# A change to a kernel

A Trainium2 kernel in raw Bass. Each change is traced through the code before it is run; then its result is given, and at the end why.

## The inputs

From the reference program:

~~~python
kernel_name = 'mk_decoder_preln_d2_seqx_r8_85d0f6'
~~~

The reference program's inputs, by name, type and shape:

~~~text
x: float32 [4, 256, 256]
ctx_512: float32 [4, 256, 64]
mask_SxS2_bk1: bool [256, 256]
mask_BxS2_bf0: bool [4, 256]
L0_attn_Wq: float32 [3, 256, 256]
L0_attn_Wk: float32 [3, 256, 256]
L0_attn_Wv: float32 [3, 256, 256]
L0_attn_fc_w: float32 [256, 256]
L0_attn_fc_b: float32 [256]
L0_xattn_W_k: float32 [64, 64]
L0_xattn_b_k: float32 [64]
L0_xattn_ln_gamma: float32 [256]
L0_xattn_ln_beta: float32 [256]
L0_ffn_W_up: float32 [16, 448, 256]
L0_ffn_W_gate: float32 [16, 448, 256]
L0_ffn_W_down: float32 [16, 256, 448]
L0_ffn_gate_inp: float32 [16, 256]
L1_attn_Wq: float32 [256, 256]
L1_attn_Wk: float32 [256, 256]
L1_attn_Wv: float32 [256, 256]
L1_attn_Wb: float32 [256, 16]
L1_attn_bb: float32 [16]
L1_attn_Wo: float32 [256, 256]
L1_xattn_Wq: float32 [64, 64]
L1_xattn_bq: float32 [64]
L1_xattn_Wk: float32 [64, 64]
L1_xattn_bk: float32 [64]
L1_ffn_gate_w: float32 [256, 64]
L1_ffn_gate_proj: float32 [64, 256, 96]
L1_ffn_up_proj: float32 [64, 256, 96]
L1_ffn_down_proj: float32 [64, 96, 256]
~~~

## The kernel

This version passes the check below. Parts that the changes do not touch are left out, as marked.

~~~python
from contextlib import ExitStack
import numpy as np
import concourse.bass as bass
from concourse import mybir
F32 = mybir.dt.float32
F32R = mybir.dt.float32r
BF16 = mybir.dt.bfloat16
F16 = mybir.dt.float16
I32 = mybir.dt.int32
U8 = mybir.dt.uint8
ALU = mybir.AluOpType
ACT = mybir.ActivationFunctionType
AX = mybir.AxisListType
P = 128
B, S, C = 4, 256, 256
TOKENS = B * S
TILES = TOKENS // P
TPB = S // P
KC = C // P
# ... lines 20 to 46 left out
    def link(instruction):
        count[0] += 1
        instruction.then_inc(semaphore, 1)
        engine.wait_ge(semaphore, count[0])
# ... lines 51 to 55 left out
        link(dve.scalar_tensor_tensor(out=t, in0=out, scalar=-0.5, in1=out, op0=ALU.mult, op1=ALU.mult))
        link(dve.tensor_tensor(t, t, v, ALU.mult))
        link(dve.scalar_tensor_tensor(out=out, in0=t, scalar=1.5, in1=out, op0=ALU.add, op1=ALU.mult))
def split_matmul(pe, out, stationary, moving, start, stop):
    for n, (a, b) in enumerate(PASSES):
        last = pe.matmul(out, stationary[a], moving[b], start=start and n == 0, stop=stop and n == 2,
                         skip_group_check=True)
    return last
def prologue(nc, k, io, norm):
    sem = lambda name: stage_semaphore(nc, k, name)
    with ExitStack() as own:
        tmp = lambda name, shape, dt: own.enter_context(nc.sbuf_tensor(name, shape, dt))
# ... lines 68 to 79 left out
        KVT, KV, QX, KX, M_, G_ = range(6)
# ... lines 81 to 83 left out
        with nc.Block() as block:
# ... lines 85 to 103 left out
            def _(pe):
                pe.wait_ge(loaded_ctx, 16 * 7)
                pe.wait_ge(ones_set, 1)
                for n, (kind, i) in enumerate(jobs):
# ... lines 108 to 123 left out
                    else:
                        for e in range(KC):
                            for d in range(KC):
                                left = (wq if kind == M_ else wv)[:, i, d, e * P:(e + 1) * P]
                                right = wk[:, i, d, :] if kind == M_ else fct[:, d, :]
# ... lines 129 to 167 left out
def norm_tensors(nc, k, scope):
    k.norms += 1
    k.xn = scope.enter_context(nc.sbuf_tensor(f"xn_{k.norms}", [P, TILES, C], F32))
    k.xt = [scope.enter_context(nc.sbuf_tensor(f"xt{s}_{k.norms}", [P, KC, TOKENS], F32R)) for s in range(2)]
class LayerNorm:
    def __init__(self, nc, k, name):
        sem = lambda what: stage_semaphore(nc, k, f"{name}_{what}")
# ... lines 175 to 180 left out
        link = make_link(dve, self.step)
# ... lines 182 to 217 left out
        sem = lambda what: stage_semaphore(nc, k, f"{name}_{what}")
# ... lines 219 to 272 left out
    sem = lambda what: stage_semaphore(nc, k, f"a0_{what}")
    with ExitStack() as own:
        tmp = lambda name, shape, dt: own.enter_context(nc.sbuf_tensor(name, shape, dt))
# ... lines 276 to 414 left out
    sem = lambda what: stage_semaphore(nc, k, f"x0_{what}")
    with ExitStack() as own:
        tmp = lambda name, shape, dt: own.enter_context(nc.sbuf_tensor(name, shape, dt))
# ... lines 418 to 514 left out
        last = dve.max(r.top8[:, t, :], logits[:, t, 0:width])
# ... lines 516 to 523 left out
        last = dve.match_replace(chosen[:, t, :], r.top8[:, t, :], logits[:, t, :], -r.least)
# ... lines 525 to 535 left out
PAIRS = E0 // 2
# ... lines 537 to 545 left out
SLOTS = P
# ... lines 547 to 549 left out
ROW = C + E0
# ... lines 551 to 556 left out
class Experts0Tables:
    def __init__(self, nc, k, io, own):
        sem = lambda what: stage_semaphore(nc, k, f"e0_{what}")
        tmp = lambda name, shape, dt: own.enter_context(nc.sbuf_tensor(f"e0_{name}", shape, dt))
# ... lines 561 to 563 left out
        self.before = tmp("before", [P, P], BF16)
        self.ones = tmp("ones", [P, P], BF16)
        self.steps = tmp("steps", [P, TILES], F32)
# ... lines 567 to 577 left out
        self.rows = nc.dram_tensor("e0_rows", (TOKENS + SLOTS, ROW), F32, kind="Internal").ap()
        self.total = nc.dram_tensor("e0_total", (TOKENS + SLOTS, C), F32, kind="Internal").ap()
        self.gate_in, self.gate_split, self.routed = sem("gate_in"), sem("gate_split"), sem("routed")
        self.const_set, self.rows_out, self.total_out = sem("const_set"), sem("rows_out"), sem("total_out")
# ... lines 582 to 585 left out
    def fetch(self, sp, e):
        pair, j, ring = e // 2, e % 2, e % W0RING
        weights_in = self.weights_in[ring]
        for m in range(2):
            whole = self.sources[m][pair].rearrange("p (k n) -> p k n", k=KC)
            to = self.w[:, ring, m * KC * H0:(m + 1) * KC * H0].rearrange("p (k n) -> p k n", k=KC)
            full, rest = H0T * P * j, 2 * H0T * P + H0R * j
            sp.dma_start(to[:, :, 0:H0T * P], whole[:, :, full:full + H0T * P]).then_inc(weights_in, 16)
            sp.dma_start(to[:, :, H0T * P:H0], whole[:, :, rest:rest + H0R]).then_inc(weights_in, 16)
        down, at = self.sources[2][pair], 2 * KC * H0
        sp.dma_start(self.w[:, ring, at:at + H0T * C], down[:, H0T * C * j:H0T * C * (j + 1)]).then_inc(weights_in, 16)
        sp.dma_start(self.w[0:H0R, ring, at + H0T * C:], down[H0R * j:H0R * (j + 1), 2 * H0T * C:]).then_inc(weights_in, 16)
    def prepare(self, pool):
        const_set = self.const_set
        split_gate(pool, self, E0)
        pool.memset(self.before[:], 1.0).then_inc(const_set, 1)
        pool.memset(self.ones[:], 1.0).then_inc(const_set, 1)
        pool.memset(self.upto[:], 1.0).then_inc(const_set, 1)
        pool.memset(self.tokens[:], 1.0).then_inc(const_set, 1)
        pool.memset(self.past[:, :, 0:1], 1.0).then_inc(const_set, 1)
        pool.memset(self.zero[:], 0.0).then_inc(const_set, 1)
        pool.iota(self.steps[:], [[P, TILES]], base=0, channel_multiplier=0,
                  allow_small_or_imprecise_dtypes=True).then_inc(const_set, 1)
        pool.iota(self.index[:], [[1, BLOCKS0_PAD]], base=0, channel_multiplier=0,
                  allow_small_or_imprecise_dtypes=True).then_inc(const_set, 1)
        pool.iota(self.lanes[:], [[1, SLOTS]], base=0, channel_multiplier=0,
                  allow_small_or_imprecise_dtypes=True).then_inc(const_set, 1)
        pool.iota(self.lane_back[:], [[0, 1]], base=0, channel_multiplier=-1,
                  allow_small_or_imprecise_dtypes=True).then_inc(const_set, 1)
        pool.iota(self.lane_spare[:], [[0, 1]], base=TOKENS, channel_multiplier=1,
                  allow_small_or_imprecise_dtypes=True).then_inc(const_set, 1)
        pool.wait_ge(const_set, 11)
        pool.affine_select(out=self.before[:], in_=self.before[:], compare_op=ALU.is_gt, fill=0.0, base=0,
                           pattern=[[1, P]], channel_multiplier=-1).then_inc(const_set, 1)
        pool.affine_select(out=self.upto[:], in_=self.upto[:], compare_op=ALU.is_ge, fill=0.0, base=0,
                           pattern=[[1, E0], [-1, E0]], channel_multiplier=0).then_inc(const_set, 1)
        pool.iota(self.tokens[:, :, 0], [[P, TILES]], base=-TOKENS, channel_multiplier=1,
                  allow_small_or_imprecise_dtypes=True).then_inc(const_set, 1)
    def write_rows(self, sp, norm):
        k = self.k
        sp.wait_ge(self.const_set, 14)
        sp.dma_start(self.rows[TOKENS:TOKENS + SLOTS, :], self.zero[:]).then_inc(self.rows_out, 16)
        sp.dma_start(self.total[TOKENS:TOKENS + SLOTS, :], self.zero[:, 0:C]).then_inc(self.total_out, 16)
        sp.dma_start(self.total[0:TOKENS, :].rearrange("(t p) c -> p t c", p=P), k.x[:]).then_inc(self.total_out, 16)
        sp.wait_ge(norm.normed, TILES)
        sp.dma_start(self.rows[0:TOKENS, 0:C].rearrange("(t p) c -> p t c", p=P), k.xn[:]).then_inc(self.rows_out, 16)
        sp.wait_ge(self.rows_out, 16 * 2)
        sp.wait_ge(self.total_out, 16 * 2)
def experts0(nc, k, io, tables):
    sem = lambda what: stage_semaphore(nc, k, f"e0_{what}")
    with ExitStack() as own:
        tmp = lambda name, shape, dt: own.enter_context(nc.sbuf_tensor(f"e0_{name}", shape, dt))
        routed, w, weights_in = tables.routed, tables.w, tables.weights_in
# ... lines 639 to 678 left out
        with nc.Block() as block:
# ... lines 680 to 832 left out
            def _(dve):
# ... lines 834 to 850 left out
                link(dve.tensor_tensor(wt[:], ex[:], chosen[:], ALU.mult))
                link(dve.tensor_reduce(wsum[:], wt[:], AX.X, ALU.add))
                link(dve.reciprocal(wsum[:], wsum[:]))
                dve.tensor_tensor(wt[:], wt[:], wsum[:].rearrange("p (t a) -> p t a", a=1).broadcast_to([P, TILES, E0]),
                                  ALU.mult).then_inc(w_ready, 1)
                dve.wait_ge(ranked, 1)
                dve.wait_ge(tables.const_set, 14)
                counts = k.ps[:, 7, TILES * E0:(TILES + 1) * E0].rearrange("p (e o) -> p e o", o=1)
                link(dve.tensor_tensor(over[:], counts.broadcast_to([P, E0, TILES]),
                                       tables.steps[:].rearrange("p (o s) -> p o s", o=1).broadcast_to([P, E0, TILES]),
                                       ALU.is_gt))
                link(dve.tensor_reduce(needed[:], over[:], AX.X, ALU.add))
                link(dve.tensor_tensor(summand[:], needed[:].rearrange("p (o e) -> p o e", o=1).broadcast_to([P, E0, E0]),
                                       tables.upto[:], ALU.mult))
                link(dve.tensor_reduce(ends[:], summand[:], AX.X, ALU.add))
                link(dve.tensor_tensor(tables.past[:, :, 1:E0 + 1],
                                       tables.index[:].rearrange("p (b o) -> p b o", o=1).broadcast_to([P, BLOCKS0_PAD, E0]),
                                       ends[:].rearrange("p (o e) -> p o e", o=1).broadcast_to([P, BLOCKS0_PAD, E0]),
# ... lines 869 to 880 left out
                def places(b):
                    some = slice(b, b + CHUNK0)
# ... lines 883 to 897 left out
                def name(b):
# ... lines 899 to 902 left out
                    dve.tensor_tensor(ids[:, b:b + 1], id_back[:, 0:1], tables.lane_spare[:], ALU.add).then_inc(id_set, 1)
# ... lines 904 to 925 left out
HN, HD = 16, 16
# ... lines 927 to 932 stand in the diff
KK, QK = range(2)
def attention1(nc, k, io):
    sem = lambda what: stage_semaphore(nc, k, f"a1_{what}")
    with ExitStack() as own:
        tmp = lambda name, shape, dt: own.enter_context(nc.sbuf_tensor(f"a1_{name}", shape, dt))
# ... lines 938 to 948 stand in the diff
        step, pads, slot_high, slot_done = sem("step"), sem("pads"), sem("slot_high"), sem("slot_done")
        a_turned, scored, maxed, exped = sem("a_turned"), sem("scored"), sem("maxed"), sem("exped")
        a_out = sem("a_out")
        e_turned, et_out, s_ready, s_turn, s_out = (sem("e_turned"), sem("et_out"), sem("s_ready"), sem("s_turn"),
                                                    sem("s_out"))
# ... lines 954 to 960 stand in the diff
            sem("added"))
# ... lines 962 to 964 left out
        not_first = tmp("not_first", [P, TPB], F32)
        inv_pad = tmp("inv", [P, BLOCK + 1, BLOCK], F32)
        inv = inv_pad[:, 0:BLOCK, :]
        with ExitStack() as first:
            norm_tensors(nc, k, first)
            ft = lambda name, shape, dt: first.enter_context(nc.sbuf_tensor(f"a1_{name}", shape, dt))
            w32 = ft("w32", [P, KC, NW + VB], F32)
            w = [ft(f"w{s}", [P, KC, NW + VB], F32R) for s in range(2)]
            tables = ft("tables", [P, TPB, 2, HD], F32)
# ... lines 974 to 976 left out
            def fetch(sp, norm):
# ... lines 978 to 982 left out
                sp.dma_start(tables[:], io["rope"].rearrange("(t p) a d -> p t a d", p=P)).then_inc(w_in, 16)
                sp.dma_start(bb[:], io["a1_bb"].rearrange("(a n) -> a n", a=1).broadcast_to([P, HN])).then_inc(w_in, 16)
                sp.dma_start(wo[:], io["a1_wo"].rearrange("(k p) n -> p k n", p=P)).then_inc(w_in, 16)
            def prepare(pool):
                pool.memset(identb[:], 0.0).then_inc(const_set, 1)
                pool.memset(mask[KK][:], 0.0).then_inc(const_set, 1)
                pool.memset(mask[QK][:], 0.0).then_inc(const_set, 1)
                pool.memset(not_first[:], 1.0).then_inc(const_set, 1)
                pool.memset(inv, 0.0).then_inc(const_set, 1)
                pool.wait_ge(const_set, 5)
                pool.affine_select(out=identb[:], in_=identb[:], compare_op=ALU.not_equal, fill=1.0, base=0,
                                   pattern=[[-1, P]], channel_multiplier=1).then_inc(const_set, 1)
                for kind, op in ((KK, ALU.is_gt), (QK, ALU.is_ge)):
                    pool.affine_select(out=mask[kind][:], in_=mask[kind][:], compare_op=op, fill=MASKED, base=0,
                                       pattern=[[-1, P]], channel_multiplier=1).then_inc(const_set, 1)
                pool.affine_select(out=not_first[:], in_=not_first[:], compare_op=ALU.is_gt, fill=0.0, base=0,
                                   pattern=[[P, TPB]], channel_multiplier=1).then_inc(const_set, 1)
                pool.affine_select(out=inv, in_=inv, compare_op=ALU.not_equal, fill=1.0, base=0,
                                   pattern=[[1, BLOCK], [-1, BLOCK]], channel_multiplier=0).then_inc(const_set, 1)
                pool.wait_ge(w_in, 16 * 7)
                pool.tensor_tensor(w[0][:], w32[:], k.one[:].rearrange("p (a c) -> p a c", a=1)
                                   .broadcast_to([P, KC, NW + VB]), ALU.mult).then_inc(w_split, 1)
# ... lines 1005 to 1007 left out
            with nc.Block() as block:
# ... lines 1009 to 1028 left out
                def _(act):
                    for t in range(TILES):
# ... lines 1031 to 1033 left out
                        act.activation(beta[:, t, :], k.ps[:, 2 * (t % 4) + 1, HN * HD:VB], ACT.Copy).then_inc(v_out, 1)
                @block.vector
                def _(dve):
# ... lines 1037 to 1047 left out
                    dve.tensor_tensor(beta[:], beta[:], bb[:].rearrange("p (a h) -> p a h", a=1).broadcast_to([P, TILES, HN]),
# ... lines 1049 to 1053 left out
        rden = tmp("rden", [P, HN, TPB], F32)
        srow = tmp("srow", [P, B, HN, TPB], F32)
# ... lines 1056 to 1080 stand in the diff
        STEPS = [("D", r, r + 1) for r in range(1, HB)]
        STEPS += [("W", 0, 3), ("W", 3, 6), ("W", 6, 9), ("W", 9, 13), ("W", 13, 16)]
        STEPS += [("Y", 0, 6), ("Y", 6, 10), ("Y", 10, 13), ("Y", 13, 16)]
# ... lines 1084 to 1091 stand in the diff
            @block.gpsimd
            def _(pool):
                pool.memset(slots[:, :, :, 3 * HD:SLOT], 0.0).then_inc(pads, 1)
                pool.memset(u[:], 0.0).then_inc(u_zeroed, 1)
                def slots_low(b, t, type_):
                    pool.wait_ge(slot_high, 3 * (TPB * b + t) + type_ + 1)
                    at = 1 if type_ == RK else 2
                    pool.tensor_tensor(slots[:, type_, :, at * HD:(at + 1) * HD], qk[:, TPB * b + t, min(type_, 1), :, :],
                                       slots[:, type_, :, 0:HD], ALU.subtract).then_inc(slot_done, 1)
                def diagonal(b, n):
                    at, kind, head = pair_of(b, n)
                    pool.wait_ge(exped, at + 1)
                    if n == 0 and b >= 1:
                        pool.wait_ge(de_out, 16 * 4 * b)
                    for q in range(P // BLOCK):
# ... lines 1107 to 1113 stand in the diff
                        if b == 0:
                            slots_low(0, 0, type_)
# ... lines 1116 to 1119 left out
                    pool.wait_ge(blk_in, 16 * (b + 1))
                    pool.wait_ge(s_in, 16 * (b + 1))
                    pool.tensor_tensor(blk, blk, s_blk[:].rearrange("p (r o) -> p r o", o=1).broadcast_to([P, BLOCK, BLOCK]),
                                       ALU.mult).then_inc(scaled, 1)
                    if b + 1 < B:
                        for type_ in range(3):
# ... lines 1126 to 1155 stand in the diff
                    t, type_, part = f // 6, f // 2 % 3, f % 2
                    if f < 2:
# ... lines 1158 to 1167 left out
                def scores(b, n):
                    at, kind, head = pair_of(b, n)
# ... lines 1170 to 1174 left out
                    for i in range(2):
                        g, rows = (head + i) // 2, slice(SLOT * i, SLOT * i + 3 * HD)
                        bank = k.ps[:, 2 * (at % 2) + i, :]
                        pe.matmul(bank[:, 0:P], left[rows, g, 0:P], lt[RK][rows, g, 0:P], start=True, stop=False,
                                  skip_group_check=True)
                        pe.matmul(bank[:, P:E1COLS], left[rows, g, P:S], lt[RK][rows, g, 0:S], start=False, stop=False,
                                  skip_group_check=True)
                    for i in range(2):
                        bank = k.ps[:, 2 * (at % 2) + i, :]
                        for col in (0, 2 * P):
                            last = pe.matmul(bank[:, col:col + P], identb[:], mask[kind][:], start=False, stop=True,
                                             skip_group_check=True)
                    last.then_inc(scored, 1)
                def turn_e(b, n):
                    at, kind, head = pair_of(b, n)
                    pe.wait_ge(exped, at + 1)
                    for i in range(2):
# ... lines 1192 to 1196 left out
                        for g in range(3):
                            last = pe.transpose(k.ps[:, 4 + i, g * P:(g + 1) * P],
                                                e[:, at % 2, i, g * P:(g + 1) * P], k.ident[:])
                        last.then_inc(e_turned, 1)
                def turn_s(b):
# ... lines 1202 to 1253 stand in the diff
                        pe.wait_ge(u_out, 16 * (b + 1))
                        pe.wait_ge(et_out, 2 * PAIRS1 * (b + 1))
                        if b + 1 < B:
                            pe.wait_ge(s_out, b + 2)
                    a = et[QK][b % 2]
                    for h in heads:
                        rows = slice(2 * HD * (h % 8 // 2), 2 * HD * (h % 8 // 2 + 1))
# ... lines 1261 to 1281 left out
                pe.wait_ge(const_set, 10)
                for it in range(B + 2):
                    front, back, done = it, it - 1, it - 2
# ... lines 1285 to 1287 left out
                    for n in range(PAIRS1):
                        row = SOLVE[n] if 0 <= back < B and n in SOLVE else -1
# ... lines 1290 to 1292 left out
                            scores(front, n)
# ... lines 1294 to 1307 stand in the diff
                        if done >= 0 and n in ATTEND:
# ... lines 1309 to 1316 left out
            def _(act):
                def slots_high(b, t, type_):
# ... lines 1319 to 1322 left out
                    act.activation(out.bitcast(F32R), qk[:, TPB * b + t, min(type_, 1), :, :]
                                   .rearrange("p h (a d) -> p h a d", a=1).broadcast_to([P, HN, 2, HD]),
                                   ACT.Copy).then_inc(slot_high, 1)
                def exps(b, n):
                    at, kind, head = pair_of(b, n)
# ... lines 1328 to 1333 left out
                    for i in range(2):
                        bank = k.ps[:, 2 * (at % 2) + i, :]
                        for t, cols in ((0, slice(0, P)), (1, slice(P, E1COLS))):
                            last = act.activation(e[:, at % 2, i, cols], bank[:, cols], ACT.Exp,
                                                  bias=nmax[:, kind, head + i, t:t + 1],
                                                  accum_out=den[:, kind, b % 2, head + i, t:t + 1])
                    last.then_inc(exped, 1)
# ... lines 1341 to 1349 stand in the diff
                           .then_inc(et_out, 1)
                def out_slots(b, f):
# ... lines 1352 to 1355 left out
                    act.activation(lt[type_][:, 4 * part:4 * part + 4, t * P:(t + 1) * P],
# ... lines 1357 to 1367 stand in the diff
                    front, done = it, it - 2
# ... lines 1369 to 1373 left out
                    for n in range(PAIRS1):
                        if done >= 0 and n == OUT_DEN:
                            act.wait_ge(den_turned, done + 1)
# ... lines 1377 to 1384 stand in the diff
                            out_e(front, n - 1)
# ... lines 1386 to 1388 left out
                        if n == 10:
# ... lines 1390 to 1392 left out
                            act.activation(s_turned[:], k.ps[0:HN * TPB, 7, 0:P], ACT.Copy).then_inc(s_out, 1)
                    if front < B:
                        out_e(front, PAIRS1 - 1)
            @block.vector
# ... lines 1397 to 1402 stand in the diff
                    pair = k.ps[:, 2 * (at % 2):2 * (at % 2) + 2, :]
                    for t, cols in ((0, slice(0, P)), (1, slice(P, E1COLS))):
                        dve.tensor_reduce(nmax[:, kind, head:head + 2, t], pair[:, :, cols], AX.X, ALU.max, negate=True)\
                           .then_inc(maxed, 1)
                def factors(b):
                    dve.wait_ge(exped, PAIRS1 * b + HN // 2)
                    link(dve.reciprocal(rden[:], den[:, KK, b % 2, :, :]))
# ... lines 1410 to 1417 stand in the diff
                wt = prod[:, W_AT:W_AT + HB * HB].rearrange("p (c j) -> p c j", c=HB)
                def invert(b, steps):
                    for kind, a, z in steps:
# ... lines 1421 to 1425 left out
                        if kind == "D":
                            terms = prod[:, 0:2 * a * a].rearrange("p (g c j) -> p g c j", g=2, c=a)
                            left = inv_d[:, :, 0:a, 0:a]
                            right = l_d[:, :, a:a + 1, 0:a].broadcast_to([P, 2, a, a])
                            to, negate = inv_d[:, :, 0:a, a], True
                        elif kind == "W":
                            terms = prod[:, 0:n * HB * (HB - a)].rearrange("p (c j k) -> p c j k", c=n, j=HB)
                            left = inv[:, a:z, a:HB].rearrange("p c (o k) -> p c o k", o=1).broadcast_to([P, n, HB, HB - a])
                            right = blk[:, HB:BLOCK, a:HB].rearrange("p (o j) k -> p o j k", o=1)\
                                .broadcast_to([P, n, HB, HB - a])
                            to, negate = wt[:, a:z, :], False
                        else:
                            terms = prod[:, 0:HB * n * z].rearrange("p (c i j) -> p c i j", c=HB, i=n)
                            left = wt[:, :, 0:z].rearrange("p c (o j) -> p c o j", o=1).broadcast_to([P, HB, n, z])
                            right = inv[:, HB:HB + z, HB + a:HB + z].rearrange("p (o j) i -> p o i j", o=1)\
                                .broadcast_to([P, HB, n, z])
                            to, negate = inv[:, 0:HB, HB + a:HB + z], True
                        link(dve.tensor_tensor(terms, left, right, ALU.mult))
                        last = dve.tensor_reduce(to, terms, AX.X, ALU.add, negate=negate)
                        if (kind, z) == ("Y", HB):
                            last.then_inc(inverted, 1)
# ... lines 1447 to 1469 stand in the diff
                    dve.wait_ge(u_product, solved(b, s + 1, part))
                    pairs = slice(heads_of(b, part)[0] // 2, (heads_of(b, part)[-1] + 1) // 2)
                    dve.tensor_copy(u[rows, t, pairs, :].rearrange("p g (a d) -> p g a d", a=4)[:, :, 0:4:3, :],
                                    k.ps[rows, bank_of(part), 256:512].rearrange("p (g a d) -> p g a d", a=2, d=HD)[:, pairs, :, :])\
                       .then_inc(u_out, done_by(b))
                def invert_den(b):
                    link(dve.reciprocal(rden[:], den[:, QK, b % 2, :, :]))
                    if b >= 1:
                        dve.wait_ge(wo_product, b)
                    for t in range(TPB):
                        last = dve.tensor_copy(
                            ot[:, :, t * P:(t + 1) * P].rearrange("p c (h d) -> p c h d", h=8),
                            rden[:, :, t:t + 1].rearrange("p (c h) o -> p c h o", c=KC).broadcast_to([P, KC, 8, HD]))
                    last.then_inc(den_ready, 1)
                def weigh_o(b):
# ... lines 1485 to 1487 left out
                    dve.tensor_tensor(flat, k.ps[:, 7, :], flat, ALU.mult).then_inc(o_ready, 1)
# ... lines 1489 to 1492 left out
                for it in range(B + 2):
                    front, back, done = it, it - 1, it - 2
                    if 0 <= back < B:
                        invert(back, IN_TURNS)
                    for n in range(PAIRS1):
                        if 0 <= back < B and n - 1 in SOLVE:
                            for part in parts(back):
# ... lines 1500 to 1509 stand in the diff
                            invert_den(done)
# ... lines 1511 to 1520 left out
def cross1(nc, k, io, weights):
    sem = lambda what: stage_semaphore(nc, k, f"x1_{what}")
    with ExitStack() as own:
        tmp = lambda name, shape, dt: own.enter_context(nc.sbuf_tensor(f"x1_{name}", shape, dt))
# ... lines 1525 to 1540 left out
        def prepare(pool):
            weights.clear_spread(pool)
            pool.wait_ge(mask_cast, 2)
            for b in range(B):
                pool.tensor_tensor(masked[:, TPB * b:TPB * (b + 1), :], query_32[:],
                                   key_32[:, b:b + 1, :].broadcast_to([P, TPB, S]), ALU.add).then_inc(mask_set, 1)
        def convert(act):
            act.wait_ge(mask_in, 32)
            act.activation(query_32[:], query_mask[:], ACT.Copy).then_inc(mask_cast, 1)
            act.activation(key_32[:], key_mask[:], ACT.Copy).then_inc(mask_cast, 1)
# ... lines 1551 to 1585 left out
        sem = lambda what: stage_semaphore(nc, k, f"e1_{what}")
        tmp = lambda name, shape, dt: own.enter_context(nc.sbuf_tensor(f"e1_{name}", shape, dt))
# ... lines 1588 to 1621 left out
    sem = lambda what: stage_semaphore(nc, k, f"e1_{what}")
    with ExitStack() as own:
        tmp = lambda name, shape, dt: own.enter_context(nc.sbuf_tensor(f"e1_{name}", shape, dt))
# ... lines 1625 to 1761 left out
        k.ps = ctx.enter_context(nc.psum_tensor("ps", [P, 8, 512], F32))
        k.x = sb("x", [P, TILES, C], F32)
        k.ident = sb("ident", [P, P], F32)
        k.one = sb("one", [P, 1], F32)
# ... lines 1766 to 1800 left out
def expert_pairs(w, down=False):
    pairs = w.reshape(PAIRS, 2, H0, C)
    rows = np.concatenate([pairs[:, 0, 0:384], pairs[:, 1, 0:384], pairs[:, 0, 384:], pairs[:, 1, 384:]], axis=1)
# ... lines 1804 to 1809 left out
def rope_tables():
# ... lines 1811 to 1814 left out
    tables = np.stack([np.concatenate([cos, cos], 1), np.concatenate([-sin, sin], 1)], axis=1)
# ... lines 1816 to 1839 left out
def kernel(**inputs):
# ... lines 1841 to 1844 left out
    io = {
        name: nc.dram_tensor(f"in_{name}", a.shape, mybir.dt.from_np(a.dtype), kind="ExternalInput").ap()
# ... lines 1847 to 1851 left out
~~~

## The check

Each version is built for the chip and then run in the instruction-level simulator with its race detector on. The run must end, and the outputs must be finite and agree with the reference within bounds. A version can fail by a data race, a semaphore race, a deadlock, NaN or inf, wrong values, a read of memory that it has not written, or a refusal by the build. The simulator fills memory that was never written with NaN and refuses most reads of bytes that still belong to an earlier tile.

## Change 1, to the kernel above

~~~diff
--- before.py
+++ after.py
@@ -927,6 +927,7 @@
 BLOCK = 32
 SLOT = 64
 GROUPS = HN * SLOT // P
+BLOCKS1 = S // BLOCK
 E1COLS = P + S
 MASKED = -1e30
 LQ, LK, RK = range(3)
@@ -938,11 +939,12 @@
         NW = 2 * HN * HD
         VB = HN * HD + HN
         qk = tmp("qk", [P, TILES, 2, HN, HD], F32)
-        v = tmp("v", [P, TILES, HN, HD], F32)
+        et_last = tmp("et11", [P, HN, E1COLS], F32)
+        v = et_last[:].rearrange("p h c -> p (h c)")[:, 0:TILES * HN * HD].rearrange("p (t h d) -> p t h d", t=TILES, h=HN)
         beta = tmp("beta", [P, TILES, HN], F32)
         wo = tmp("wo", [P, KC, C], F32)
-        de = nc.dram_tensor("a1_de", (B, HN, TPB, P // BLOCK, BLOCK, BLOCK), F32, kind="Internal").ap()
-        dy = nc.dram_tensor("a1_dy", (B, HN, TPB, P // BLOCK, BLOCK, BLOCK), F32, kind="Internal").ap()
+        de = nc.dram_tensor("a1_de", (B, 4, HN // 4, TPB, P // BLOCK, BLOCK, BLOCK), F32, kind="Internal").ap()
+        dy = nc.dram_tensor("a1_dy", (B, 4, HN // 4, TPB, P // BLOCK, BLOCK, BLOCK), F32, kind="Internal").ap()
         ds = nc.dram_tensor("a1_ds", (B, HN * TPB, P), F32, kind="Internal").ap()
         w_in, w_split, const_set = sem("w_in"), sem("w_split"), sem("const_set")
         projected, roped, v_out, rotated = sem("projected"), sem("roped"), sem("v_out"), sem("rotated")
@@ -954,7 +956,7 @@
         de_out, ds_out, blk_in, s_in, inverted, dy_out = (sem("de_out"), sem("ds_out"), sem("blk_in"), sem("s_in"),
                                                           sem("inverted"), sem("dy_out"))
         xt_in = [sem("xt_in0"), sem("xt_in1")]
-        c_product, c_out, c_turned, v_ready = sem("c_product"), sem("c_out"), sem("c_turned"), sem("v_ready")
+        v_in, share_in = sem("v_in"), [sem("share_in0"), sem("share_in1")]
         r_product, r_ready, u_product, u_out = sem("r_product"), sem("r_ready"), sem("u_product"), sem("u_out")
         o_product, o_ready, den_ready, den_turned, den_out, wo_product, added = (
             sem("o_product"), sem("o_ready"), sem("den_ready"), sem("den_turned"), sem("den_out"), sem("wo_product"),
@@ -1056,25 +1058,29 @@
         s_turned = tmp("s_turned", [HN * TPB, P], F32)
         s_blk = tmp("s_blk", [P, BLOCK], F32)
         e = tmp("e", [P, 2, 2, E1COLS], F32)
-        dg = tmp("dg", [P, HN, TPB, BLOCK], F32)
+        dg = tmp("dg", [P, 4, HN // 4, TPB, BLOCK], F32)
         blk_pad = tmp("blk", [P, BLOCK + 1, BLOCK], F32)
         blk = blk_pad[:, 0:BLOCK, :]
         prod = tmp("prod", [P, BLOCK * BLOCK], F32)
         u = tmp("u", [P, TPB, HN // 2, 4 * HD], F32)
         u_of = lambda t, h: u[:, t, h // 2, 3 * HD * (h % 2):3 * HD * (h % 2) + HD]
         u_padded = lambda t, h: u[:, t, h // 2, 2 * HD * (h % 2):2 * HD * (h % 2) + 2 * HD]
-        rhs = tmp("rhs", [P, HN, HD], F32)
+        vq = tmp("vq", [P, P // BLOCK, TILES, HN // 4, HD], F32)
+        share = tmp("share", [P, 2, P // BLOCK, HN // 4, TPB], F32)
+        s_by_quarter = tmp("s_by_quarter", [P, 2, 4, HN // 4, TPB], F32)
+        rhs = tmp("rhs", [P, HN // 4, HD], F32)
         ot = tmp("ot", [P, KC, S], F32)
-        et = [[tmp(f"et{kind}{j}", [P, HN, E1COLS], F32) for j in range(2)] for kind in range(2)]
-        xt = [tmp(f"xtri{j}", [P, HN, TPB, BLOCK], F32) for j in range(2)]
+        et = [[et_last if (kind, j) == (QK, 1) else tmp(f"et{kind}{j}", [P, HN, E1COLS], F32) for j in range(2)]
+              for kind in range(2)]
+        xt = [tmp(f"xtri{j}", [P, HN // 4, BLOCKS1, BLOCK], F32) for j in range(2)]
         PAIRS1 = HN
         parts = lambda b: range(2) if b == B - 1 else range(1)
         done_by = lambda b: 2 // len(parts(b))
         heads_of = lambda b, part: range(HN * part // len(parts(b)), HN * (part + 1) // len(parts(b)))
-        chunks_of = lambda b, part: range(part, part + 1) if b == B - 1 else range(KC)
         bank_of = lambda part: 4 if part else 6
         solved = lambda b, s, part: 2 * (8 * b + s - 1) + (part + 1) * done_by(b)
-        rest_solved = lambda b, s, part: 2 * (6 * b + s - (1 if s < 4 else 2)) + (part + 1) * done_by(b)
+        rest_solved = lambda b, s, part: 2 * (7 * b + s - 1) + (part + 1) * done_by(b)
+        quarter = lambda h: slice(BLOCK * (h % 4), BLOCK * (h % 4 + 1))
         pair_of = lambda b, n: (PAIRS1 * b + n, n // (HN // 2), 2 * (n % (HN // 2)))
         HB = BLOCK // 2
         W_AT = 3 * HB * HB
@@ -1084,8 +1090,7 @@
         OWN = {12: STEPS[0:5], 13: STEPS[5:8], 14: STEPS[8:10], 15: STEPS[10:12]}
         IN_TURNS = STEPS[12:22]
         BEFORE = {0: STEPS[22:23], 1: STEPS[23:24]}
-        SOLVE = {6: 0, 7: 1, 8: 2, 9: 3, 11: 4, 12: 5, 13: 6, 14: 7}
-        CROSS = 10
+        SOLVE = {6 + s: s for s in range(BLOCKS1)}
         ATTEND = {0: range(0, 3), 1: range(3, 6), 2: range(6, 9), 3: range(9, 12), 4: range(12, 16)}
         INVERT_DEN, TURN_DEN, OUT_DEN, WEIGH_O, PROJECT, ADD = 0, 1, 2, 5, 6, 7
         with nc.Block() as block:
@@ -1107,7 +1112,7 @@
                         for t in range(TPB):
                             col = (2 * P if t else 0) + BLOCK * q
                             rows = slice(BLOCK * q, BLOCK * (q + 1))
-                            pool.tensor_copy(dg[rows, head:head + 2, t, :], e[rows, at % 2, :, col:col + BLOCK])\
+                            pool.tensor_copy(dg[rows, head % 4:head % 4 + 2, head // 4, t, :], e[rows, at % 2, :, col:col + BLOCK])\
                                 .then_inc(diag_out, 1)
                 for b in range(B):
                     for type_ in range(3):
@@ -1126,30 +1131,41 @@
                             slots_low(b + 1, 0, type_)
             @block.sync
             def _(sp):
+                for q in range(P // BLOCK):
+                    for g in range(4):
+                        sp.dma_start(vq[BLOCK * g:BLOCK * (g + 1), q, :, :, :], v[BLOCK * q:BLOCK * (q + 1), :, g:HN:4, :]).then_inc(v_in, 16)
                 for b in range(B):
                     sp.wait_ge(diag_out, 8 * (HN // 2) * (b + 1))
                     for q in range(P // BLOCK):
-                        sp.dma_start(de[b, :, :, q, :, :].rearrange("h t r c -> r (h t) c"),
-                                     dg[BLOCK * q:BLOCK * (q + 1), :, :, :].rearrange("r h t c -> r (h t) c"))\
+                        sp.dma_start(de[b, :, :, :, q, :, :].rearrange("g i t r c -> r (g i t) c"),
+                                     dg[BLOCK * q:BLOCK * (q + 1), :, :, :, :].rearrange("r g i t c -> r (g i t) c"))\
                           .then_inc(de_out, 16)
                     sp.wait_ge(de_out, 16 * 4 * (b + 1))
                     if b >= 1:
                         sp.wait_ge(inverted, b)
                     sp.dma_start(blk.rearrange("p r c -> p (r c)"),
-                                 de[b].rearrange("h t q r c -> (h t q) (r c)")).then_inc(blk_in, 16)
+                                 de[b].rearrange("g i t q r c -> (g i t q) (r c)")).then_inc(blk_in, 16)
                     sp.wait_ge(s_out, b + 1)
                     sp.dma_start(ds[b], s_turned[:]).then_inc(ds_out, 16)
                     sp.wait_ge(ds_out, 16 * (b + 1))
                     sp.dma_start(s_blk[:], ds[b].rearrange("a (q r) -> (a q) r", q=P // BLOCK)).then_inc(s_in, 16)
+                    if b >= 2:
+                        sp.wait_ge(r_product, 14 * (b - 1))
+                        sp.wait_ge(r_ready, 14 * (b - 1))
+                    for q in range(P // BLOCK):
+                        for g in range(4):
+                            sp.dma_start(share[BLOCK * g:BLOCK * (g + 1), b % 2, q, :, :],
+                                         s_by_quarter[BLOCK * q:BLOCK * (q + 1), b % 2, g, :, :])\
+                              .then_inc(share_in[b % 2], 16)
                     sp.wait_ge(inverted, b + 1)
-                    sp.dma_start(dy[b].rearrange("h t q c r -> (h t q) (c r)"),
+                    sp.dma_start(dy[b].rearrange("g i t q c r -> (g i t q) (c r)"),
                                  inv.rearrange("p c r -> p (c r)")).then_inc(dy_out, 16)
                     sp.wait_ge(dy_out, 16 * (b + 1))
                     if b >= 2:
                         sp.wait_ge(u_product, 16 * (b - 1))
-                    for q in range(P // BLOCK):
-                        sp.dma_start(xt[b % 2][BLOCK * q:BLOCK * (q + 1), :, :, :].rearrange("c h t r -> c (h t) r"),
-                                     dy[b, :, :, q, :, :].rearrange("h t c r -> c (h t) r")).then_inc(xt_in[b % 2], 16)
+                    for g in range(4):
+                        sp.dma_start(xt[b % 2][BLOCK * g:BLOCK * (g + 1), :, :, :].rearrange("c i s r -> c (i s) r"),
+                                     dy[b, g].rearrange("i t q c r -> c (i t q) r")).then_inc(xt_in[b % 2], 16)
             @block.tensor
             def _(pe):
                 def turn_slots(b, f):
@@ -1202,52 +1218,43 @@
                     pe.wait_ge(s_ready, b + 1)
                     if b >= 2:
                         pe.wait_ge(added, b - 1)
-                    pe.transpose(k.ps[0:HN * TPB, 7, 0:P], srow[:, b, :, :].rearrange("p h t -> p (h t)"), k.ident[:])\
+                    pe.transpose(k.ps[0:HN * TPB, 7, 0:P], s_by_quarter[:, b % 2, :, :, :].rearrange("p g i t -> p (g i t)"), k.ident[:])\
                       .then_inc(s_turn, 1)
-                def cross_rest(b, part):
-                    pe.wait_ge(u_out, solved(b, 4, part))
-                    for h in heads_of(b, part):
-                        rows = slice(2 * HD * (h % 8 // 2), 2 * HD * (h % 8 // 2 + 1))
-                        last = pe.matmul(k.ps[rows, bank_of(part), P * (h // 8):P * (h // 8 + 1)], u_padded(0, h),
-                                         et[KK][b % 2][:, h, P:2 * P], start=h % 2 == 0, stop=h % 2 == 1,
-                                         skip_group_check=True)
-                    last.then_inc(c_product, done_by(b))
-                def cross_turn(b, part):
-                    pe.wait_ge(c_out, 2 * b + (part + 1) * done_by(b))
-                    for c in chunks_of(b, part):
-                        last = pe.transpose(k.ps[:, bank_of(part), c * P:(c + 1) * P], ot[:, 0, c * P:(c + 1) * P],
-                                            k.ident[:])
-                    last.then_inc(c_turned, done_by(b))
                 def solve_rest(b, s, part):
                     t, q = s // 4, s % 4
-                    rows = slice(BLOCK * q, BLOCK * (q + 1))
-                    if q == 0:
+                    if s == 0:
                         return
                     pe.wait_ge(u_out, solved(b, s, part))
-                    for h in heads_of(b, part):
+                    a, sums = et[KK][b % 2], k.ps[:, bank_of(part), 0:HN // 4 * HD].rearrange("p (i d) -> p i d", d=HD)
+                    if t == 1:
+                        for h in heads_of(b, part):
+                            last = pe.matmul(sums[quarter(h), h // 4, :], a[:, h, P + BLOCK * q:P + BLOCK * (q + 1)], u_of(0, h),
+                                             start=True, stop=q == 0, skip_group_check=True)
+                    if q > 0:
                         col = (2 * P if t else 0) + BLOCK * q
-                        last = pe.matmul(k.ps[rows, bank_of(part), h * HD:(h + 1) * HD],
-                                         et[KK][b % 2][0:BLOCK * q, h, col:col + BLOCK], u_of(t, h)[0:BLOCK * q, :],
-                                         start=True, stop=True, skip_group_check=True)
+                        for h in heads_of(b, part):
+                            last = pe.matmul(sums[quarter(h), h // 4, :], a[0:BLOCK * q, h, col:col + BLOCK],
+                                             u_of(t, h)[0:BLOCK * q, :], start=t == 0, stop=True, skip_group_check=True)
                     last.then_inc(r_product, done_by(b))
                 def solve_block(b, s, part):
-                    t, q = s // 4, s % 4
+                    q = s % 4
                     rows = slice(BLOCK * q, BLOCK * (q + 1))
                     if s == 0 and part == 0:
+                        if b == 0:
+                            pe.wait_ge(v_in, 16 * 16)
                         pe.wait_ge(xt_in[b % 2], 16 * 4 * (b // 2 + 1))
                         pe.wait_ge(et_out, 2 * PAIRS1 * b + (HN if b < B - 1 else 2 * HN))
                         if b >= 1:
                             pe.wait_ge(u_out, 16 * b)
                             pe.wait_ge(o_product, b)
                             pe.wait_ge(den_out, b)
-                    if s == 4:
-                        pe.wait_ge(v_ready, 2 * b + (part + 1) * done_by(b))
-                    elif s > 0:
+                    if s > 0:
                         pe.wait_ge(r_ready, rest_solved(b, s, part))
                     for h in heads_of(b, part):
-                        right = rhs[rows, h, :] if q else v[rows, TPB * b + t, h, :]
+                        right = rhs[quarter(h), h // 4, :] if s else vq[quarter(h), 0, TPB * b, h // 4, :]
                         last = pe.matmul(k.ps[rows, bank_of(part), 256 + h * HD:256 + (h + 1) * HD],
-                                         xt[b % 2][rows, h, t, :], right, start=True, stop=True, skip_group_check=True)
+                                         xt[b % 2][quarter(h), h // 4, s, :], right, start=True, stop=True,
+                                         skip_group_check=True)
                     last.then_inc(u_product, done_by(b))
                 def attend(b, heads):
                     if heads[0] == 0:
@@ -1294,14 +1301,8 @@
                         if row >= 0:
                             for part in parts(back):
                                 solve_rest(back, row, part)
-                        if 0 <= back < B and n == CROSS:
-                            for part in parts(back):
-                                cross_rest(back, part)
                         if front < B and n >= 1:
                             turn_e(front, n - 1)
-                        if 0 <= back < B and n == CROSS:
-                            for part in parts(back):
-                                cross_turn(back, part)
                         if row >= 0:
                             for part in parts(back):
                                 solve_block(back, row, part)
@@ -1341,9 +1342,11 @@
                 def out_e(b, n):
                     at, kind, head = pair_of(b, n)
                     if b >= 2 and n == 0:
-                        act.wait_ge(r_product, 12 * (b - 1))
+                        act.wait_ge(r_product, 14 * (b - 1))
                     if b >= 2 and n == HN // 2:
                         act.wait_ge(o_product, b - 1)
+                    if b == 1 and n == HN // 2:
+                        act.wait_ge(v_in, 16 * 16)
                     for i in range(2):
                         act.wait_ge(e_turned, 2 * at + i + 1)
                         act.activation(et[kind][b % 2][:, head + i, :], k.ps[:, 4 + i, 0:E1COLS], ACT.Copy)\
@@ -1357,11 +1360,6 @@
                                    k.ps[:, 4 + f % 2, :].rearrange("p (g c) -> p g c", g=4), ACT.Copy)\
                        .then_inc(a_out, 1)
                 act.wait_ge(pads, 1)
-                def out_cross(b):
-                    for part in parts(b):
-                        cols = slice(P * chunks_of(b, part)[0], P * (chunks_of(b, part)[-1] + 1))
-                        act.wait_ge(c_product, 2 * b + (part + 1) * done_by(b))
-                        act.activation(ot[:, 0, cols], k.ps[:, bank_of(part), cols], ACT.Copy).then_inc(c_out, done_by(b))
                 for type_ in range(3):
                     slots_high(0, 0, type_)
                 for it in range(B + 2):
@@ -1377,8 +1375,6 @@
                             act.activation(ot[:].rearrange("p c s -> p (c s)"), k.ps[:, 6, :], ACT.Copy).then_inc(den_out, 1)
                         if front < B:
                             exps(front, n)
-                        if 0 <= it - 1 < B and n == CROSS:
-                            out_cross(it - 1)
                         if front >= B:
                             continue
                         if n >= 1:
@@ -1397,6 +1393,7 @@
             def _(dve):
                 link = make_link(dve, step)
                 dve.wait_ge(u_zeroed, 1)
+                dve.wait_ge(v_in, 16 * 16)
                 def maxima(b, n):
                     at, kind, head = pair_of(b, n)
                     dve.wait_ge(scored, at + 1)
@@ -1410,8 +1407,12 @@
                     s = srow[:, b, :, :]
                     link(dve.tensor_tensor(s, rden[:], beta[:, TPB * b:TPB * (b + 1), :].rearrange("p t h -> p h t"),
                                            ALU.mult))
-                    dve.tensor_tensor(s, s, not_first[:].rearrange("p (a t) -> p a t", a=1).broadcast_to([P, HN, TPB]),
-                                      ALU.mult).then_inc(s_ready, 1)
+                    link(dve.tensor_tensor(s, s, not_first[:].rearrange("p (a t) -> p a t", a=1).broadcast_to([P, HN, TPB]),
+                                           ALU.mult))
+                    if b >= 2:
+                        dve.wait_ge(share_in[b % 2], 16 * 16 * (b // 2))
+                    dve.tensor_copy(s_by_quarter[:, b % 2, :, :, :], s.rearrange("p (i g) t -> p g i t", g=4))\
+                       .then_inc(s_ready, 1)
                 diagonal_of = lambda t: (t[:].rearrange("p r c -> p (r c)").rearrange("p (g m) -> p g m", g=2)
                                          [:, :, 0:HB * BLOCK].rearrange("p g (r c) -> p g r c", r=HB))
                 inv_d, l_d = diagonal_of(inv_pad), diagonal_of(blk_pad)
@@ -1447,23 +1448,18 @@
                         else:
                             link(last)
                 def right_side(b, s, part):
-                    t, q = s // 4, s % 4
-                    rows = slice(BLOCK * q, BLOCK * (q + 1))
                     if s == 0:
                         return
-                    if s == 4:
-                        rows = slice(0, P)
-                        dve.wait_ge(c_turned, 2 * b + (part + 1) * done_by(b))
-                    else:
-                        dve.wait_ge(r_product, rest_solved(b, s, part))
-                    heads = slice(heads_of(b, part)[0], heads_of(b, part)[-1] + 1)
-                    f = srow[rows, b, heads, t:t + 1].broadcast_to([rows.stop - rows.start, len(heads_of(b, part)), HD])
-                    link(dve.tensor_tensor(rhs[rows, heads, :],
-                                           k.ps[rows, bank_of(part), 0:HN * HD].rearrange("p (h d) -> p h d", h=HN)[:, heads, :], f,
-                                           ALU.mult))
-                    v_part = v[rows, TPB * b + t, heads, :]
-                    dve.tensor_tensor(v_part if s == 4 else rhs[rows, heads, :], v_part, rhs[rows, heads, :],
-                                      ALU.subtract).then_inc(v_ready if s == 4 else r_ready, done_by(b))
+                    if s == 1 and part == 0:
+                        dve.wait_ge(share_in[b % 2], 16 * 16 * (b // 2 + 1))
+                    dve.wait_ge(r_product, rest_solved(b, s, part))
+                    some = slice(heads_of(b, part)[0] // 4, (heads_of(b, part)[-1] + 1) // 4)
+                    f = share[:, b % 2, s % 4, some, s // 4:s // 4 + 1].broadcast_to([P, len(heads_of(b, part)) // 4, HD])
+                    link(dve.tensor_tensor(rhs[:, some, :],
+                                           k.ps[:, bank_of(part), 0:HN // 4 * HD].rearrange("p (i d) -> p i d", d=HD)[:, some, :],
+                                           f, ALU.mult))
+                    dve.tensor_tensor(rhs[:, some, :], vq[:, s % 4, TPB * b + s // 4, some, :], rhs[:, some, :], ALU.subtract)\
+                       .then_inc(r_ready, done_by(b))
                 def out_u(b, s, part):
                     t, q = s // 4, s % 4
                     rows = slice(BLOCK * q, BLOCK * (q + 1))
@@ -1500,10 +1496,7 @@
                                 out_u(back, SOLVE[n - 1], part)
                         if front < B:
                             maxima(front, n)
-                        if 0 <= back < B and n == CROSS:
-                            for part in parts(back):
-                                right_side(back, 4, part)
-                        if 0 <= back < B and n in SOLVE and SOLVE[n] != 4:
+                        if 0 <= back < B and n in SOLVE:
                             for part in parts(back):
                                 right_side(back, SOLVE[n], part)
                         if done >= 0 and n == INVERT_DEN:
~~~

### Trace

1. Hunks in diff order:
- `BLOCKS1` = 256//32 = 8.
- `v` becomes a view of `et_last` ("et11"); `de`/`dy` are reindexed (g, i, t, q).
- Semaphores `c_*` and `v_ready` go; `v_in` and `share_in[2]` arrive.
- `dg`, `rhs` and `xt` are reshaped; `vq`, `share` and `s_by_quarter` are new; `rest_solved` now counts 7 per batch; `quarter(h)` is new.
- `SOLVE` = {6..13: 0..7}; `CROSS` is gone.
- Pool: `dg` destination. Sync: 16 `vq` loads, 16 `share` loads per b, 4 `xt` loads by g.
- PE: `turn_s` source; the cross functions are removed; `solve_rest` carries the cross term; `solve_block` uses `quarter(h)`.
- Act: `r_product` 14, a `v_in` wait, `out_cross` removed. DVE: `v_in` wait, `s_by_quarter` copy, new `right_side`.

2. Space, per partition. `v` loses 8192 B as a separate tensor. `vq` is 4·8·4·16·4 = 8192 B. `share` and `s_by_quarter` are 256 B each, and `rhs` falls from 1024 to 256 B. `xt` stays 4·8·32·4 = 4096 B, equal to 16·2·32·4. Growth in the second stage is -256 B. In the first stage the early 24 KiB allocation stands in for 8 KiB, while three other 24 KiB `et` tensors do not exist yet. The name "et11" is not made twice, since the list takes `et_last` at (QK, 1).

3. Does `et[QK][1]` overwrite `v` before it is copied? It is first written by `out_e(1, 8)`, and `act.wait_ge(v_in, 16 * 16)` stands at b == 1, n == 8. The loads are 4·4 = 16 DMAs at 16 each, 256 in all. The wait is for the full total, so all have landed. Batch 0 uses `et[QK][0]`.

4. Layouts. In `dg`, head 6 goes to g = 2..3, i = 1, which agrees with g = h%4, i = h//4. `de[b, g, i, t, q]` reads back as partition (g i t q). `s_by_quarter` is (g i t) from `"p (i g) t -> p g i t"`; transposed and split by q, `s_blk` is (g i t q) too. `dy[b, g]` arranged as c (i t q) r fills `xt[quarter g, i, s, :]` with s = 4t+q. The source strides i = 8192, t = 4096, q = 1024 merge. The `share` source and destination are both [32, 4, 2]. The layouts agree.

5. `share` reuse. At b = 2, SP waits `r_product >= 14` and `r_ready >= 14`. Batch 0 gives s = 1..7, two each, so 14. `factors(2)` waits `share_in[0] >= 256`, the complete b = 0 load. That load was issued after `s_out >= 1`, which itself follows the transpose that read the slot. `right_side(2, 1)` waits 512; batches 0 and 2 give 512. Could SP block in a cycle? Batch 0 is solved in it = 1, before `s_out` reaches 3 in it = 2, and `factors(2)` needs only the load issued for b = 0. No cycle shows in the printed lines.

6. `rhs` reuse. `solve_rest(s)` waits `u_out >= solved(b, s)`, which follows `u_product` of block s-1, hence the end of the reads of the old `rhs`. DVE then waits `r_product >= rest_solved`: b = 1, s = 1 gives 14+2 = 16, and s = 7 gives 12+14+2 = 28. The last batch splits at i = 0:2 and 2:4, with steps of 1. Removing the cross functions also removes the partial use of `ot` as scratch; no remaining printed reader needs the `c_*` waits.

7. Does the accumulation in `solve_rest` survive the start flags? Take b = 0, s = 5: t = 1, q = 1, bank 6. The first loop runs h = 0..15 with `start=True, stop=q == 0`, writing partitions `quarter(h)`, columns 16·(h//4). The heads of quadrant 0 are h = 0, 4, 8, 12, at columns 0, 16, 32, 48. Per the Trainium skill's PSUM page, a first-matmul flag clears the written bits of the whole 2 KiB bank on the quadrants written, and leaves the data.
- h = 0 clears the quadrant's bits and sets columns 0..15.
- h = 4 clears them, and sets only 16..31.
- h = 8 clears again, and sets 32..47.
- h = 12 clears again, and leaves only 48..63 set.

The second loop begins after all 16 starts and issues `start=t == 0`, which is False. For h = 0 the bits of columns 0..15 are clear, so the matmul overwrites the cross term. The same holds for h = 4 and 8. Only h = 12 adds. In the other quadrants likewise: heads 0..11 lose their term and 12..15 keep it.

8. Could the bank-wide clear not be in force here? The passing `scores` starts only `bank[:, 0:P]` and writes `bank[:, P:E1COLS]` with `start=False`, in banks reused every second pair. It yields fresh scores only if the start at columns 0..127 clears the bits of the rest of the bank. So the clear is relied on already. The removed `cross_rest` closed each pair (h even start, h odd accumulate) before the next start, so it did not meet this. `skip_group_check=True` means no group check need refuse the new order.

9. Extent. s = 1..3 (t = 0) has a single matmul per head, and s = 4 (q = 0) only the cross matmul, so both are right. At s = 5, 6, 7 the product of `a[:, h, P + ...]` with `u_of(0, h)` over 128 earlier tokens is dropped for 12 of 16 heads. In the last batch each part has 8 heads, so the first four of each part lose it, 8 of 16. `right_side` then subtracts a sum that is too small, giving finite but wrong `u`, which feeds later blocks and `attend`.

10. Row tiles. `solve_block` for h = 0, 1, 2, 3 reads partitions 0, 32, 64, 96 and writes one bank and one quadrant `rows`, with no wait between them. The PSUM page says different row tiles may not write one bank at once, and reports errors or silently wrong sums. Is this met first? It is a collision hazard on the chip; whether the simulator's detector orders two writes of the same engine queue as safe is not shown. It remains a second candidate.

11. Operands. DVE multiplies one PSUM input with SBUF `share`, then two SBUF inputs, all from partition 0. The matmul operands share start partition `quarter(h)`, or 0 in `solve_rest`. These are legal by the printed shapes.

12. Weighing. The lost cross term is certain on every schedule and touches half of the tokens of each sequence. The values stay finite, as PSUM holds written data. The row-tile conflict could be reported earlier if modelled. The forecast is wrong values.

Verdict before the run: it gives wrong values (chance of passing: 5 in 100).

### Result

The version failed with a data race.

~~~text
PsumBankConflict: PSUM bank conflict (core 0): PE WRITE(ps) and the earlier PE WRITE(ps) both use PSUM bank 6, partitions 0-31, and nothing orders them: the earlier instruction is PE instruction #2203 and engine PE is only synchronized with PE instructions through #2188. PSUM collision: two Tensor Engine matmuls from different row tiles (stationary operands at SBUF partitions 0 and 32, tiling mode 32x32) write the same PSUM bank quadrant (partitions 0-31 and 0-31) without ordering. The PE array runs different row tiles of one tiling mode concurrently; on trn2 this is NRT error 1004 (PSUM_COLLISION) at 4 or more fp32 columns per matmul and silently wrong sums at 1-2 columns.
Prior Instruction I-9852 :  PE Matmult wait:S[a1_et_out]>=16 out=[dt.float32@ps_set+3328:[[4096, 32], [1, 16]]] in=[dt.float32@a1_vq_set:[[2048, 32], [1, 16]], dt.float32@a1_xtri0_set:[[1024, 32], [1, 32]]] start_tensor_calc=True stop_tensor_calc=True tile_size=(32, 32) tile_position=(0, 0) 
Current Instruction I-9853 :  PE Matmult out=[dt.float32@ps_set+3344:[[4096, 32], [1, 16]]] in=[dt.float32@a1_vq_set+65536:[[2048, 32], [1, 16]], dt.float32@a1_xtri0_set+32768:[[1024, 32], [1, 32]]] start_tensor_calc=True stop_tensor_calc=True tile_size=(32, 32) tile_position=(32, 0) 
~~~

## Trying a fix

Step 10 found it: in `solve_block`, I-9852 and I-9853, heads 0 and 1, use row tiles 0 and 32 and write bank 6, partitions 0-31. Row tiles need waits between them; no spare bank shows. Step 7's start order in `solve_rest` needs mending too.

~~~diff
--- before.py
+++ after.py
@@ -958,4 +958,5 @@
         xt_in = [sem("xt_in0"), sem("xt_in1")]
         v_in, share_in = sem("v_in"), [sem("share_in0"), sem("share_in1")]
+        tile_done = sem("tile_done")
         r_product, r_ready, u_product, u_out = sem("r_product"), sem("r_ready"), sem("u_product"), sem("u_out")
         o_product, o_ready, den_ready, den_turned, den_out, wo_product, added = (
@@ -1169,4 +1170,5 @@
             @block.tensor
             def _(pe):
+                end_tile = make_link(pe, tile_done)
                 def turn_slots(b, f):
                     t, type_, part = f // 6, f // 2 % 3, f % 2
@@ -1227,11 +1229,10 @@
                     pe.wait_ge(u_out, solved(b, s, part))
                     a, sums = et[KK][b % 2], k.ps[:, bank_of(part), 0:HN // 4 * HD].rearrange("p (i d) -> p i d", d=HD)
-                    if t == 1:
-                        for h in heads_of(b, part):
+                    col = (2 * P if t else 0) + BLOCK * q
+                    for h in heads_of(b, part):
+                        if t == 1:
                             last = pe.matmul(sums[quarter(h), h // 4, :], a[:, h, P + BLOCK * q:P + BLOCK * (q + 1)], u_of(0, h),
                                              start=True, stop=q == 0, skip_group_check=True)
-                    if q > 0:
-                        col = (2 * P if t else 0) + BLOCK * q
-                        for h in heads_of(b, part):
+                        if q > 0:
                             last = pe.matmul(sums[quarter(h), h // 4, :], a[0:BLOCK * q, h, col:col + BLOCK],
                                              u_of(t, h)[0:BLOCK * q, :], start=t == 0, stop=True, skip_group_check=True)
@@ -1251,9 +1252,12 @@
                     if s > 0:
                         pe.wait_ge(r_ready, rest_solved(b, s, part))
-                    for h in heads_of(b, part):
-                        right = rhs[quarter(h), h // 4, :] if s else vq[quarter(h), 0, TPB * b, h // 4, :]
-                        last = pe.matmul(k.ps[rows, bank_of(part), 256 + h * HD:256 + (h + 1) * HD],
-                                         xt[b % 2][quarter(h), h // 4, s, :], right, start=True, stop=True,
-                                         skip_group_check=True)
+                    for g in range(4):
+                        for h in heads_of(b, part)[g::4]:
+                            right = rhs[quarter(h), h // 4, :] if s else vq[quarter(h), 0, TPB * b, h // 4, :]
+                            last = pe.matmul(k.ps[rows, bank_of(part), 256 + h * HD:256 + (h + 1) * HD],
+                                             xt[b % 2][quarter(h), h // 4, s, :], right, start=True, stop=True,
+                                             skip_group_check=True)
+                        if g < 3:
+                            end_tile(last)
                     last.then_inc(u_product, done_by(b))
                 def attend(b, heads):
~~~

Heads now run by quarter, and PE waits for each row tile's last matmul before the next tile starts. The fourth group keeps the `u_product` increment, so counts stand. In `solve_rest` each head adds its own term right after its start, before another start clears the bits. New risks are one more semaphore, no more than the four removed ones allowed, and mixed tile sizes in one bank, all from row 0. Layouts and counts retrace well, so a pass is likely. Chance of passing: 85 in 100.

The patched version passed the check.

The run confirms that the patched version as a whole passes; it was not run on a chip. The waits order the colliding row tiles and so cure the fault, giving up their overlap, at three waits per `solve_block` call. "Row tiles need waits between them" is too wide: the message speaks of one bank quadrant, so outputs in separate quadrants would escape it. No run tested the `solve_rest` hunk alone.

## Why change 1 failed

The Trainium skill's PSUM page has the deciding rule: two TensorE writes from different row tiles of one tiling mode may not meet in one bank and quadrant, even at disjoint columns. Before the change `xt` and the right operand both used `rows`, so one step stayed in a single row tile. The failing form is a hazard on the chip too: its writes are 16 fp32 columns wide, and the page reports error 1004 at 4 or more.

The lost cross term has its own rule: a start clears the written bits of its whole bank and quadrant, so a group that is to add must do so before another start there.

The trace in hindsight. Step 10 found the exact pair, then left it as "a second candidate" because "whether the simulator's detector orders two writes of the same engine queue as safe is not shown". The PSUM page states the rule as a measured hardware error, and the skill's TensorE page shows matmuls in different row groups starting about 4 ns apart. Step 12 then called the lost cross term "certain on every schedule" and the conflict only possible. The conflict was just as certain, and earlier: it occurs in the first `solve_block` at b = 0, s = 0, while the lost term needs s = 5.

The second fault, in steps 7 to 9, follows from the code and the PSUM page, though its values were not run. The patched version does not have it, since each head's own product now follows its cross term before the next start. Step 12's "half of the tokens" overstates it: the term is dropped directly for s = 5, 6, 7, which is 96 of 256 tokens.

To carry over. When a change moves matmul operands to per-head start partitions, list for each pair without a wait the row tile and the output's PSUM bank and quadrant. Different row tiles of one tiling mode in one bank and quadrant collide despite the shared queue.
